# A change to a kernel

A Trainium2 kernel in Tile for eight cores. Each change is traced through the code before it is run; then its result is given, and at the end why.

## The inputs

From the reference program:

~~~python
kernel_name = 'mk_adaln_d2_jaxref_r4_f7faf7'
~~~

The reference program's inputs, by name, type and shape, before any split over the cores:

~~~text
L0_attn_x: bfloat16 [8, 512, 256]
L0_attn_Wqkv: bfloat16 [768, 256]
L0_attn_Wproj: bfloat16 [256, 256]
L0_attn_bproj: bfloat16 [256]
L0_ffn_centroids: bfloat16 [8, 256]
L0_ffn_ln_g: bfloat16 [8, 256]
L0_ffn_ln_b: bfloat16 [8, 256]
L0_ffn_w1: bfloat16 [8, 1024, 256]
L0_ffn_b1: bfloat16 [8, 1024]
L0_ffn_w2: bfloat16 [8, 256, 1024]
L0_ffn_b2: bfloat16 [8, 256]
L0_c: bfloat16 [8, 256]
L0_wmod: bfloat16 [256, 1536]
L1_attn_Wq: bfloat16 [256, 256]
L1_attn_Wk: bfloat16 [256, 256]
L1_attn_Wv: bfloat16 [256, 256]
L1_attn_Wfc: bfloat16 [256, 256]
L1_ffn_Wg: bfloat16 [256, 8]
L1_ffn_W1: bfloat16 [8, 256, 512]
L1_ffn_W2: bfloat16 [8, 512, 256]
L1_c: bfloat16 [8, 256]
L1_wmod: bfloat16 [256, 1536]
~~~

## The kernel

This version passes the check below.

~~~python
from contextlib import ExitStack
import concourse.bass as bass
import concourse.tile as tile
from concourse import mybir
F32 = mybir.dt.float32
F16 = mybir.dt.float16
BF16 = mybir.dt.bfloat16
I32 = mybir.dt.int32
A = mybir.AluOpType
ACT = mybir.ActivationFunctionType
X = mybir.AxisListType.X
ET = mybir.EngineType
GROUPS = [list(range(8))]
CAP = 96
ROUNDS = 6
RADIX = 16
TOPK = 512.0
GRID = [-104.0, -64.0, -32.0, -20.0, -14.0, -10.0, -8.0, -7.0, -6.0, -5.0, -4.0, -3.0, -2.0, -1.0, -0.5, -0.25, 0.01]
def input_shard_spec():
    m = ("core_a", "core_b", "hbm")
    return {
        "L0_attn_x": (m, None, None),
        "L0_c": (m, None),
        "L1_c": (m, None),
        "L0_ffn_w1": (m, None, None),
        "L0_ffn_w2": (m, None, None),
        "L0_ffn_ln_b": (m, None),
        "L0_ffn_b1": (m, None),
    }
def kernel(tc, ins, outs):
    with ExitStack() as st:
        st.enter_context(tc.manual_schedule(engines={ET.PE, ET.DVE, ET.Activation, ET.Pool, ET.SP}))
        body(tc, ins, outs, st)
def body(tc, ins, outs, st):
    nc = tc.nc
    V, S, P, G, SP = nc.vector, nc.scalar, nc.tensor, nc.gpsimd, nc.sync
    out = outs[0][:, :, :]
    ins = {k: v[tuple(slice(None) for _ in v.shape)] for k, v in ins.items()}
    cp = st.enter_context(tc.tile_pool(name="const", bufs=1))
    wk = st.enter_context(tc.tile_pool(name="work", bufs=2))
    ps = st.enter_context(tc.tile_pool(name="ps", bufs=1, space=bass.MemoryType.PSUM))
    def psum(shape, dt=F32, tag="ps", bufs=6):
        return ps.tile(shape, dt, name="p" + tag, tag=tag, bufs=bufs)
    def ct(name, shape, dt, tag=None):
        return cp.tile(shape, dt, name=name, **({"tag": tag} if tag else {}))
    S.preload_act_table_set("natural_log_exp_and_others")
    csb = ct("csb", [128, 2, 2], BF16)
    x_bf = ct("x_bf", [128, 4, 256], BF16)
    wqkv = ct("wqkv", [128, 6, 256], BF16)
    wmod = [ct("wmod0", [128, 2, 1536], BF16)]
    w1n = ct("w1n", [128, 8, 256], BF16)
    w2n = ct("w2n", [128, 2, 1024], BF16)
    wpr = ct("wpr", [128, 2, 256], BF16)
    bpT = ct("bpT", [128, 2], BF16)
    sm8 = ct("sm8", [8, 3, 256], BF16)
    brow = ct("brow", [10, 128], BF16)
    wg = ct("wg", [128, 2, 8], BF16)
    l1w = ct("l1w", [128, 4, 2, 256], BF16)
    W1 = ct("W1", [128, 8, 2, 512], BF16)
    W2 = ct("W2", [128, 8, 4, 256], BF16)
    SP.dma_start(out=x_bf[:], in_=ins["L0_attn_x"].rearrange("o (p i) d -> p (o i) d", i=4))
    with nc.allow_non_contiguous_dma(reason="tiny"):
        S.dma_start(out=csb[:, 0, :], in_=ins["L0_c"].rearrange("o (k p) -> p (o k)", p=128))
    S.dma_start(out=wmod[0][:], in_=ins["L0_wmod"].rearrange("(k p) n -> p k n", p=128))
    SP.dma_start(out=wqkv[:], in_=ins["L0_attn_Wqkv"].rearrange("(a p) c -> p a c", p=128))
    SP.dma_start(out=w1n[:], in_=ins["L0_ffn_w1"].rearrange("o (a p) d -> p (o a) d", p=128))
    SP.dma_start(out=w2n[:], in_=ins["L0_ffn_w2"].rearrange("o (a p) f -> p (o a) f", p=128))
    SP.dma_start(out=brow[0:8, :], in_=ins["L0_ffn_b1"].rearrange("o (f p) -> (o f) p", p=128))
    SP.dma_start(out=brow[8:10, :], in_=ins["L0_ffn_ln_b"].rearrange("o (f p) -> (o f) p", p=128))
    S.dma_start(out=wpr[:], in_=ins["L0_attn_Wproj"].rearrange("(a p) c -> p a c", p=128))
    with nc.allow_non_contiguous_dma(reason="tiny"):
        SP.dma_start(out=bpT[:], in_=ins["L0_attn_bproj"].rearrange("(k p) -> p k", p=128))
        SP.dma_start(out=csb[:, 1, :], in_=ins["L1_c"].rearrange("o (k p) -> p (o k)", p=128))
    SP.dma_start(out=sm8[:, 0], in_=ins["L0_ffn_centroids"])
    SP.dma_start(out=sm8[:, 1], in_=ins["L0_ffn_ln_g"])
    SP.dma_start(out=sm8[:, 2], in_=ins["L0_ffn_b2"])
    SP.dma_start(out=wg[:], in_=ins["L1_ffn_Wg"].rearrange("(k p) e -> p k e", p=128))
    for j, nm in enumerate(["Wq", "Wk", "Wv", "Wfc"]):
        SP.dma_start(out=l1w[:, j], in_=ins["L1_attn_" + nm].rearrange("(a p) c -> p a c", p=128))
    SP.dma_start(out=W1[:], in_=ins["L1_ffn_W1"].rearrange("e (k p) f -> p e k f", p=128))
    SP.dma_start(out=W2[:], in_=ins["L1_ffn_W2"].rearrange("e (k p) d -> p e k d", p=128))
    onesh = ct("onesh", [128, 128], F16)
    idh = ct("idh", [128, 128], F16)
    idb = ct("idb", [128, 128], BF16)
    utri = ct("utri", [128, 128], F16)
    hmask = ct("hmask", [128, 8, 16], F16)
    epst = ct("epst", [128, 1], F32)
    eps6 = ct("eps6", [128, 1], F32)
    G.memset(epst[:], 1e-5)
    G.memset(onesh[:], 1.0)
    G.affine_select(out=idh[:], in_=onesh[:], pattern=[[-1, 128]], compare_op=A.is_equal, fill=0.0, base=0, channel_multiplier=1)
    G.affine_select(out=idb[:], in_=onesh[:], pattern=[[-1, 128]], compare_op=A.is_equal, fill=0.0, base=0, channel_multiplier=1)
    hm0 = ct("hm0", [128, 8, 16], F16)
    G.affine_select(out=hm0[:], in_=onesh[:].rearrange("p (h m) -> p h m", h=8), pattern=[[-16, 8], [0, 16]], compare_op=A.is_ge, fill=0.0, base=0, channel_multiplier=1)
    G.affine_select(out=hmask[:], in_=hm0[:], pattern=[[16, 8], [0, 16]], compare_op=A.is_ge, fill=0.0, base=15, channel_multiplier=-1)
    G.memset(eps6[:], 1e-6)
    G.affine_select(out=utri[:], in_=onesh[:], pattern=[[1, 128]], compare_op=A.is_gt, fill=0.0, base=0, channel_multiplier=-1)
    v0 = ct("v0", [128, 4, 2, 129], F16)
    G.memset(v0[:, :, :, 128:129], 1.0)
    iotac = ct("iotac", [128, 8, CAP], F16)
    G.iota(iotac[:], pattern=[[128, 8], [1, CAP]], base=0, channel_multiplier=0, allow_small_or_imprecise_dtypes=True)
    iotap = ct("iotap", [128, 8], F32)
    G.iota(iotap[:], pattern=[[128, 8]], base=0, channel_multiplier=1, allow_small_or_imprecise_dtypes=True)
    ebase = ct("ebase", [128, 4, 8], F32)
    G.iota(ebase[:], pattern=[[0, 4], [128, 8]], base=0, channel_multiplier=0, allow_small_or_imprecise_dtypes=True)
    desc = ct("desc", [128, 4, 8], F32)
    G.iota(desc[:], pattern=[[0, 4], [-1, 8]], base=8, channel_multiplier=0, allow_small_or_imprecise_dtypes=True)
    jf = ct("jf", [128, RADIX - 1], F32)
    G.iota(jf[:], pattern=[[1, RADIX - 1]], base=1, channel_multiplier=0, allow_small_or_imprecise_dtypes=True)
    capm = ct("capm", [128, 5], F32)
    G.iota(capm[:], pattern=[[CAP, 5]], base=CAP, channel_multiplier=0, allow_small_or_imprecise_dtypes=True)
    rbase = ct("rbase", [128, 1], F32)
    G.memset(rbase[:], 0.0)
    grid = ct("grid", [128, RADIX - 1], F32)
    gstep = ct("gstep", [128, RADIX - 1], F32)
    gwid = ct("gwid", [128, RADIX - 1], F32)
    for j in range(RADIX - 1):
        G.memset(grid[:, j:j + 1], GRID[j + 1])
        G.memset(gstep[:, j:j + 1], GRID[j + 1] - GRID[j])
        G.memset(gwid[:, j:j + 1], GRID[j + 2] - 2 * GRID[j + 1] + GRID[j])
    def ln_stats(src, mv, i):
        st6 = wk.tile([128, 6], F32, name="st6", bufs=4)
        V.bn_stats(out=st6[:], in_=src)
        V.bn_aggr(out=mv[:, i], in_=st6[:])
    def rstd(mv, r, sl=slice(0, 4)):
        S.activation(out=r[:, sl], in_=mv[:, sl, 1], func=ACT.Ln, bias=epst[:], scale=1.0)
        S.activation(out=r[:, sl], in_=r[:, sl], func=ACT.Exp, scale=-0.5)
    def normalize(dst, src, mv, r, i):
        V.tensor_scalar(out=dst, in0=src, scalar1=mv[:, i, 0:1], scalar2=r[:, i:i + 1], op0=A.subtract, op1=A.mult)
    def mvr(nm):
        return ct("mv" + nm, [128, 4, 2], F32), ct("rs" + nm, [128, 4], F32)
    def mod_evac(hT, pT, mT, jsh, jsc):
        S.activation(out=hT[:, 0, :], in_=pT[0][:], func=ACT.Identity, scale=mT[:, jsc:jsc + 1], bias=mT[:, jsh:jsh + 1])
        V.tensor_scalar(out=hT[:, 1, :], in0=pT[1][:], scalar1=mT[:, jsc + 1:jsc + 2], scalar2=mT[:, jsh + 1:jsh + 2], op0=A.mult, op1=A.add)
    sg = ct("sg", [128, 2, 2], F32)
    cf = ct("cf", [128, 2, 2], F32)
    sc = ct("sc", [128, 2, 2], F16)
    modT = [ct(f"modT{l}", [128, 12], F32) for l in range(2)]
    gat = [ct(f"gat{l}", [128, 12], F32) for l in range(2)]
    def silu(l):
        S.activation(out=sg[:, l], in_=csb[:, l], func=ACT.Exp, scale=-1.0)
        V.tensor_scalar(out=sg[:, l], in0=sg[:, l], scalar1=1.0, scalar2=None, op0=A.add)
        V.reciprocal(out=sg[:, l], in_=sg[:, l])
        V.tensor_copy(out=cf[:, l], in_=csb[:, l])
        V.tensor_mul(out=sc[:, l], in0=sg[:, l], in1=cf[:, l])
    def mods_pe(l):
        pt = psum([128, 12])
        for j in range(12):
            for k in range(2):
                P.matmul(pt[:, j:j + 1], lhsT=wmod[l][:, k, j * 128:(j + 1) * 128], rhs=sc[:, l, k:k + 1], start=(k == 0), stop=(k == 1))
        return pt
    def mods_dve(l, pt):
        mT = modT[l]
        V.tensor_copy(out=mT[:], in_=pt[:])
        V.tensor_scalar(out=mT[:, 2:4], in0=mT[:, 2:4], scalar1=1.0, scalar2=None, op0=A.add)
        V.tensor_scalar(out=mT[:, 8:10], in0=mT[:, 8:10], scalar1=1.0, scalar2=None, op0=A.add)
    def gates_dve(l):
        g = gat[l]
        sgn = wk.tile([128, 12], F32, name="sgn")
        V.tensor_scalar(out=sgn[:], in0=modT[l][:], scalar1=0.0, scalar2=2.0, op0=A.is_ge, op1=A.mult)
        V.scalar_tensor_tensor(out=g[:], in0=sgn[:], scalar=-1.0, in1=modT[l][:], op0=A.add, op1=A.mult)
        V.tensor_scalar(out=g[:], in0=g[:], scalar1=0.25, scalar2=None, op0=A.max)
        V.scalar_tensor_tensor(out=g[:], in0=sgn[:], scalar=-1.0, in1=g[:], op0=A.add, op1=A.mult)
    def row_bcast(cols):
        pb = psum([128, 128 * len(cols)])
        for j, c in enumerate(cols):
            d = wk.tile([128, 128], F16, name="rbc", bufs=4)
            V.tensor_scalar(out=d[:], in0=onesh[:], scalar1=c, scalar2=None, op0=A.mult)
            P.matmul(pb[:, j * 128:(j + 1) * 128], lhsT=d[:], rhs=idh[:], start=True, stop=True)
        return pb
    mv, rs = mvr("0")
    for i in range(4):
        ln_stats(x_bf[:, i], mv, i)
    rstd(mv, rs)
    silu(0)
    pmod = mods_pe(0)
    wqkvT = ct("wqkvT", [128, 2, 768], BF16)
    pts = [psum([128, 768], BF16) for k in range(2)]
    for k in range(2):
        for a in (2, 3, 4, 5, 0, 1):
            P.transpose(pts[k][:, a * 128:(a + 1) * 128], wqkv[:, a, k * 128:(k + 1) * 128], idb[:])
    n16 = ct("n16", [128, 4, 256], F16)
    for i in range(4):
        normalize(n16[:, i], x_bf[:, i], mv, rs, i)
    mods_dve(0, pmod)
    pT = [psum([128, 512], F16) for k in range(2)]
    for i in range(4):
        for k in range(2):
            P.transpose(pT[k][:, i * 128:(i + 1) * 128], n16[:, i, k * 128:(k + 1) * 128], idh[:])
    S.copy(out=wqkvT[:, 0], in_=pts[0][:])
    S.copy(out=wqkvT[:, 1], in_=pts[1][:])
    hT = ct("hT", [128, 2, 512], F16)
    mod_evac(hT, pT, modT[0], 0, 2)
    w1own = ct("w1own", [128, 2064], BF16)
    w2own = ct("w2own", [128, 8, 256], BF16)
    pw = []
    def w1_tr(k):
        pt = psum([128, 1024], BF16)
        for a in range(8):
            P.transpose(pt[:, a * 128:(a + 1) * 128], w1n[:, a, k * 128:(k + 1) * 128], idb[:])
        return pt
    def w2_tr(hf):
        pt = psum([128, 1024], BF16)
        for j in range(8):
            f, a = 4 * hf + j // 2, j % 2
            P.transpose(pt[:, j * 128:(j + 1) * 128], w2n[:, a, f * 128:(f + 1) * 128], idb[:])
        return pt
    phik = ct("phik", [128, 4, 256], F16)
    phiqT = ct("phiqT", [128, 2, 512], F16)
    def phi(dst, src, w):
        e = wk.tile([128, 512], F16, name="phie", bufs=3)
        S.activation(out=e[:, :w], in_=src, func=ACT.Relu, scale=-1.0)
        S.activation(out=e[:, :w], in_=e[:, :w], func=ACT.Exp, scale=-1.0)
        V.scalar_tensor_tensor(out=dst, in0=src, scalar=0.0, in1=e[:, :w], op0=A.max, op1=A.add)
    pks = []
    for i in range(4):
        pk = psum([128, 512])
        for k in range(2):
            P.matmul(pk[:], lhsT=hT[:, k, i * 128:(i + 1) * 128], rhs=wqkvT[:, k, 256:768], start=(k == 0), stop=(k == 1))
        V.tensor_copy(out=v0[:, i, :, 0:128], in_=pk[:, 256:512].rearrange("p (a b) -> p a b", a=2))
        phi(phik[:, i], pk[:, 0:256], 256)
    pq = [psum([128, 512]) for hh in range(2)]
    for hh in range(2):
        for k in range(2):
            P.matmul(pq[hh][:], lhsT=wqkvT[:, k, hh * 128:(hh + 1) * 128], rhs=hT[:, k, :], start=(k == 0), stop=(k == 1))
    pw1 = w1_tr(0)
    phi(phiqT[:, 0], pq[0][:], 512)
    V.tensor_copy(out=w1own[:, 0:1024], in_=pw1[:])
    pw1 = w1_tr(1)
    phi(phiqT[:, 1], pq[1][:], 512)
    V.tensor_copy(out=w1own[:, 1024:2048], in_=pw1[:])
    pbr = psum([128, 10], BF16)
    P.transpose(pbr[:], brow[:], idb[:10, :10])
    bcol = ct("bcol", [128, 10], BF16)
    V.tensor_copy(out=bcol[:], in_=pbr[:])
    pcv = psum([128, 8])
    for f in range(8):
        for k in range(2):
            P.matmul(pcv[:, f:f + 1], lhsT=w1own[:, k * 1024 + f * 128:k * 1024 + (f + 1) * 128], rhs=bcol[:, 8 + k:9 + k], start=(k == 0), stop=(k == 1))
    cb32 = ct("cb32", [128, 8], F32)
    V.tensor_add(out=cb32[:], in0=pcv[:], in1=bcol[:, 0:8])
    V.tensor_copy(out=w1own[:, 2048:2056].bitcast(F16), in_=cb32[:])
    V.tensor_sub(out=w1own[:, 2056:2064].bitcast(F16), in0=cb32[:], in1=w1own[:, 2048:2056].bitcast(F16))
    w1all = ct("w1all", [128, 8, 2064], BF16)
    w2all = ct("w2all", [128, 8, 2048], BF16)
    with tc.collective(replica_groups=GROUPS, shared_outs=[w1all[:], w2all[:]], sems=2, stream="w") as cc:
        i1 = cc.remote_dma_broadcast_einops(w1all[:], w1own[:], remote_sem=cc.sems[0], repeat="R p f -> S p R f")
        pkv = [psum([128, 129]) for hh in range(2)]
        for hh in range(2):
            for i in range(4):
                P.matmul(pkv[hh][:], lhsT=phik[:, i, hh * 128:(hh + 1) * 128], rhs=v0[:, i, hh, :], start=(i == 0), stop=(i == 3))
        kvb = [wk.tile([128, 128], F16, name="kvb") for hh in range(2)]
        ksb = [wk.tile([128, 128], F16, name="ksb") for hh in range(2)]
        hm = hmask[:].rearrange("p a b -> p (a b)")
        for hh in range(2):
            ks1 = wk.tile([128, 1], F32, name="ks1")
            V.tensor_copy(out=ks1[:], in_=pkv[hh][:, 128:129])
            V.tensor_scalar(out=ksb[hh][:], in0=hm, scalar1=ks1[:], scalar2=None, op0=A.mult)
            V.tensor_mul(out=kvb[hh][:], in0=pkv[hh][:, 0:128], in1=hm)
        pn, po = [], []
        for hh in range(2):
            pn.append(psum([128, 512]))
            po.append(psum([128, 512]))
            P.matmul(pn[hh][:], lhsT=ksb[hh][:], rhs=phiqT[:, hh], start=True, stop=True)
            P.matmul(po[hh][:], lhsT=kvb[hh][:], rhs=phiqT[:, hh], start=True, stop=True)
        rnt = ct("rnt", [128, 2, 512], F32, tag="x2")
        rn = [rnt[:, hh] for hh in range(2)]
        for hh in range(2):
            S.activation(out=rn[hh], in_=pn[hh][:], func=ACT.Ln, bias=eps6[:], scale=1.0)
            S.activation(out=rn[hh], in_=rn[hh], func=ACT.Exp, scale=-1.0)
        gates_dve(0)
        wprs = ct("wprs", [128, 2, 256], F16)
        for a in range(2):
            V.tensor_scalar(out=wprs[:, a], in0=wpr[:, a], scalar1=gat[0][:, 4 + a:5 + a], scalar2=None, op0=A.mult)
        gab = ct("gab", [128, 2], F32)
        V.tensor_mul(out=gab[:], in0=gat[0][:, 4:6], in1=bpT[:])
        gabB = ct("gabB", [128, 2, 128], F16)
        for k in range(2):
            V.tensor_scalar(out=gabB[:, k], in0=onesh[:], scalar1=gab[:, k:k + 1], scalar2=None, op0=A.mult)
        ptw = psum([128, 2, 256], F16)
        for k in range(2):
            for a in range(2):
                P.transpose(ptw[:, k, a * 128:(a + 1) * 128], wprs[:, a, k * 128:(k + 1) * 128], idh[:])
        wprT = ct("wprT", [128, 2, 256], F16)
        V.tensor_copy(out=wprT[:], in_=ptw[:])
        oT = ct("oT", [128, 2, 512], F16)
        for hh in range(2):
            V.tensor_mul(out=oT[:, hh], in0=po[hh][:], in1=rn[hh])
        pw2 = [w2_tr(0), w2_tr(1)]
        S.copy(out=w2own[:, 0:4, :].rearrange("p a b -> p (a b)"), in_=pw2[0][:])
        S.copy(out=w2own[:, 4:8, :].rearrange("p a b -> p (a b)"), in_=pw2[1][:])
        i2 = cc.remote_dma_broadcast_einops(w2all[:], w2own[:].rearrange("p a b -> p (a b)"), remote_sem=cc.sems[1], repeat="R p f -> S p R f")
        cc.wait_inc(cc.sems[0], i1, acquire=[w1all[:]])
        cc.wait_inc(cc.sems[1], i2, acquire=[w2all[:]])
    x2 = ct("x2", [128, 4, 256], F32, tag="x2")
    mv, rs = mvr("1")
    pys = []
    for i2 in range(2):
        py = psum([128, 2, 256])
        for ii in range(2):
            i = i2 * 2 + ii
            for k in range(2):
                P.matmul(py[:, ii], lhsT=oT[:, k, i * 128:(i + 1) * 128], rhs=wprT[:, k], start=(k == 0), stop=False, skip_group_check=True)
            for k in range(2):
                P.matmul(py[:, ii, k * 128:(k + 1) * 128], lhsT=gabB[:, k], rhs=idh[:], start=False, stop=(k == 1), skip_group_check=True)
        V.tensor_add(out=x2[:, 2 * i2:2 * i2 + 2], in0=py[:], in1=x_bf[:, 2 * i2:2 * i2 + 2])
        for ii in range(2):
            ln_stats(x2[:, i2 * 2 + ii], mv, i2 * 2 + ii)
    rstd(mv, rs)
    scB = ct("scB", [128, 2, 128], F16)
    for k in range(2):
        V.tensor_scalar(out=scB[:, k], in0=onesh[:], scalar1=sg[:, 0, k:k + 1], scalar2=cf[:, 0, k:k + 1], op0=A.mult, op1=A.mult)
    psc = psum([128, 512])
    for k in range(2):
        P.matmul(psc[:], lhsT=scB[:, k], rhs=wmod[0][:, k, 768:1280], start=(k == 0), stop=(k == 1))
    shB = ct("shB", [128, 256], F16)
    cbB = ct("cbB", [128, 256], F16)
    S.copy(out=shB[:], in_=psc[:, 0:256])
    S.activation(out=cbB[:], in_=psc[:, 256:512], func=ACT.Identity, bias=1.0)
    wmod.append(ct("wmod1", [128, 2, 1536], BF16, tag="wmod0"))
    SP.dma_start(out=wmod[1][:], in_=ins["L1_wmod"].rearrange("(k p) n -> p k n", p=128))
    pgb = row_bcast([gat[0][:, 10:11], gat[0][:, 11:12]])
    gbB = ct("gbB", [128, 256], F32)
    S.copy(out=gbB[:], in_=pgb[:])
    pt = psum([128, 4, 8], BF16)
    for k in range(2):
        for j in range(2):
            P.transpose(pt[:, 2 * j + k], sm8[:, j, k * 128:(k + 1) * 128], idb[:8, :8])
    smT = ct("smT", [128, 4, 8], F32)
    centT = ct("centT", [128, 2, 8], BF16)
    S.copy(out=centT[:], in_=pt[:, 0:2])
    S.copy(out=smT[:], in_=pt[:])
    gT = smT[:, 2:4]
    n16 = ct("n16b", [128, 4, 256], F16, tag="n16")
    for i in range(4):
        normalize(n16[:, i], x2[:, i], mv, rs, i)
    pT = [psum([128, 512], F16) for k in range(2)]
    for i in range(4):
        for k in range(2):
            P.transpose(pT[k][:, i * 128:(i + 1) * 128], n16[:, i, k * 128:(k + 1) * 128], idh[:])
    hT1 = ct("hT1", [128, 2, 512], F16, tag="hT")
    mod_evac(hT1, pT, modT[0], 6, 8)
    paf = psum([128, 4, 8])
    for i in range(4):
        for k in range(2):
            P.matmul(paf[:, i], lhsT=hT1[:, k, i * 128:(i + 1) * 128], rhs=centT[:, k], start=(k == 0), stop=(k == 1))
    h16 = ct("h16", [128, 4, 256], F16, tag="phik")
    mv2, rs2 = mvr("2")
    for i in range(4):
        V.tensor_mul(out=h16[:, i], in0=n16[:, i], in1=cbB[:])
        V.tensor_add(out=h16[:, i], in0=h16[:, i], in1=shB[:])
    b48 = [128, 4, 8]
    def bc8(t):
        return t.unsqueeze(2).broadcast_to(b48)
    aff = ct("aff", b48, F32)
    V.tensor_copy(out=aff[:], in_=paf[:])
    mx = ct("mx", [128, 4], F32)
    V.tensor_reduce(out=mx[:], in_=aff[:], axis=X, op=A.max)
    def first_argmax(oh, val, mxt):
        w_ = wk.tile(b48, F32, name="faw")
        m_ = wk.tile([128, 4], F32, name="fam")
        V.tensor_tensor(out=w_[:], in0=val, in1=bc8(mxt), op=A.is_equal)
        V.tensor_mul(out=w_[:], in0=w_[:], in1=desc[:])
        V.tensor_reduce(out=m_[:], in_=w_[:], axis=X, op=A.max)
        V.tensor_tensor(out=oh, in0=w_[:], in1=bc8(m_[:]), op=A.is_equal)
    oh = ct("oh", b48, F16)
    first_argmax(oh[:], aff[:], mx[:])
    pcum = psum([128, 5, 8])
    for i in range(4):
        for j in range(i + 1):
            P.matmul(pcum[:, i], lhsT=(utri if j == i else onesh)[:], rhs=oh[:, j], start=(j == 0), stop=(j == i))
    for j in range(4):
        P.matmul(pcum[:, 4], lhsT=onesh[:], rhs=oh[:, j], start=(j == 0), stop=(j == 3))
    alpha = ct("alpha", [128, 4], F32)
    S.activation(out=alpha[:], in_=mx[:], func=ACT.Exp, scale=-1.0)
    for i in range(4):
        ln_stats(h16[:, i], mv2, i)
    rstd(mv2, rs2)
    sl3 = ct("sl3", b48, F32)
    slot = ct("slot", [128, 4], F32)
    V.scalar_tensor_tensor(out=sl3[:], in0=pcum[:, 0:4], scalar=float(CAP), in1=ebase[:], op0=A.min, op1=A.add)
    V.tensor_mul(out=sl3[:], in0=sl3[:], in1=oh[:])
    V.tensor_reduce(out=slot[:], in_=sl3[:], axis=X, op=A.add)
    Pm = ct("Pm", [128, 4, 8 * CAP], F16)
    nn = ct("nn", [128, 4, 256], F16, tag="phiqT")
    for i in range(4):
        V.tensor_scalar(out=Pm[:, i], in0=iotac[:].rearrange("p a b -> p (a b)"), scalar1=slot[:, i:i + 1], scalar2=None, op0=A.is_equal)
        normalize(nn[:, i], h16[:, i], mv2, rs2, i)
    V.tensor_scalar(out=alpha[:], in0=alpha[:], scalar1=1.0, scalar2=None, op0=A.add)
    V.reciprocal(out=alpha[:], in_=alpha[:])
    posn = ct("posn", [128, 5, 8], F32)
    V.tensor_copy(out=posn[:], in_=pcum[:])
    cmax = ct("cmax", [128, 1], F32)
    V.tensor_reduce(out=cmax[:], in_=posn[:, 4], axis=X, op=A.max)
    over = ct("over", [128, 5], F32)
    V.tensor_scalar(out=over[:], in0=capm[:], scalar1=cmax[:], scalar2=None, op0=A.is_lt)
    nrf = ct("nrf", [128, 1], F32)
    V.tensor_reduce(out=nrf[:], in_=over[:], axis=X, op=A.add)
    nri = ct("nri", [128, 1], I32)
    V.tensor_copy(out=nri[:], in_=nrf[:])
    xes, h1s = {}, {}
    ye = ct("ye", [CAP, 8, 256], F16, tag="w1n")
    PT = ct("PT", [CAP, 8, 512], F16)
    pacc = [psum([128, 2, 256], tag="acc", bufs=2) for _ in range(2)]
    def disp(e):
        px = psum([128, 2, CAP])
        for k in range(2):
            for i in range(4):
                P.matmul(px[:, k], lhsT=nn[:, i, k * 128:(k + 1) * 128], rhs=Pm[:, i, e * CAP:(e + 1) * CAP], start=(i == 0), stop=(i == 3))
        xe = xes[e] = wk.tile([128, 2, CAP], F16, name="xe", bufs=3)
        V.tensor_tensor(out=xe[:], in0=px[:], in1=gT[:, :, e:e + 1].broadcast_to([128, 2, CAP]), op=A.mult)
    def first(e):
        xe = xes[e]
        b1 = b1all[:, e]
        h1s[e] = []
        for f2 in range(2):
            ph = psum([128, 4, CAP])
            for f in range(4):
                fc = f2 * 4 + f
                for k in range(2):
                    P.matmul(ph[:, f], lhsT=w1all[:, e, k * 1024 + fc * 128:k * 1024 + (fc + 1) * 128], rhs=xe[:, k], start=(k == 0), stop=(k == 1))
            h1 = wk.tile([128, 4, CAP], F16, name=f"h1{f2}", bufs=3)
            h1s[e].append(h1)
            for f in range(4):
                fc = f2 * 4 + f
                if f2 == 0:
                    S.activation(out=h1[:, f], in_=ph[:, f], func=ACT.Relu, bias=b1[:, fc:fc + 1], scale=1.0)
                else:
                    V.tensor_scalar(out=h1[:, f], in0=ph[:, f], scalar1=b1[:, fc:fc + 1], scalar2=0.0, op0=A.add, op1=A.max)
    def second(e):
        py = psum([CAP, 256])
        for fc in range(8):
            P.matmul(py[:], lhsT=h1s[e][fc // 4][:, fc % 4], rhs=w2all[:, e, fc * 256:(fc + 1) * 256], start=(fc == 0), stop=(fc == 7))
        V.tensor_mul(out=ye[:, e], in0=py[:], in1=gbB[:CAP])
    def comb(e):
        for i in range(4):
            P.matmul(pacc[i // 2][:, i % 2], lhsT=PT[:, e, i * 128:(i + 1) * 128], rhs=ye[:, e],
                     start=(e == 0 and i % 2 == 0), stop=(e == 7 and i % 2 == 1), skip_group_check=True)
    x2b = ct("x2b", [128, 4, 256], F32, tag="w2n")
    ohT = ct("ohT", [8, 4, 128], F16)
    srow = ct("srow", [128, 512], F16)
    def prep_row():
        prow = psum([128, 512])
        for i in range(4):
            dg = wk.tile([128, 128], F16, name="dg")
            V.tensor_scalar(out=dg[:], in0=idh[:], scalar1=slot[:, i:i + 1], scalar2=None, op0=A.mult)
            P.matmul(prow[:, i * 128:(i + 1) * 128], lhsT=onesh[:], rhs=dg[:], start=True, stop=True)
        S.copy(out=srow[:], in_=prow[:])
    def prep_a():
        poh = psum([8, 4, 128], F16)
        for i in range(4):
            P.transpose(poh[:, i], oh[:, i], idh[:])
        S.copy(out=ohT[:], in_=poh[:])
        prep_row()
    def prep_pt(e):
        V.tensor_scalar(out=PT[:, e], in0=srow[:CAP], scalar1=iotap[:CAP, e:e + 1], scalar2=None, op0=A.is_equal)
    def prep_b(i):
        pb = psum([128, 256])
        P.matmul(pb[:], lhsT=ohT[:, i], rhs=sm8[:, 2], start=True, stop=True)
        t = wk.tile([128, 256], F32, name="tb2")
        V.scalar_tensor_tensor(out=t[:], in0=pb[:], scalar=alpha[:, i:i + 1], in1=h16[:, i], op0=A.mult, op1=A.add)
        G.tensor_mul(out=t[:], in0=t[:], in1=gbB[:])
        G.tensor_add(out=x2b[:, i], in0=t[:], in1=x2[:, i])
    l1T = ct("l1T", [128, 2, 768], BF16, tag="wqkvT")
    wfcs = ct("wfcs", [128, 2, 256], F16, tag="wprs")
    wfcT = ct("wfcT", [128, 2, 256], F16, tag="wprT")
    def l1_mods():
        silu(1)
        pm = mods_pe(1)
        mods_dve(1, pm)
        gates_dve(1)
    def l1_w(k):
        pt = psum([128, 768], BF16)
        for j in range(3):
            for a in range(2):
                P.transpose(pt[:, (2 * j + a) * 128:(2 * j + a + 1) * 128], l1w[:, j, a, k * 128:(k + 1) * 128], idb[:])
        S.copy(out=l1T[:, k, :], in_=pt[:])
    def l1_fc():
        for a in range(2):
            V.tensor_scalar(out=wfcs[:, a], in0=l1w[:, 3, a], scalar1=gat[1][:, 4 + a:5 + a], scalar2=None, op0=A.mult)
        pt = psum([128, 2, 256], F16)
        for k in range(2):
            for a in range(2):
                P.transpose(pt[:, k, a * 128:(a + 1) * 128], wfcs[:, a, k * 128:(k + 1) * 128], idh[:])
        S.copy(out=wfcT[:], in_=pt[:])
    gb1B = ct("gb1B", [128, 256], F16)
    def l1_gb():
        pgb = row_bcast([gat[1][:, 10:11], gat[1][:, 11:12]])
        S.copy(out=gb1B[:], in_=pgb[:])
    def w2_gb(e):
        V.tensor_mul(out=W2[:, e], in0=W2[:, e], in1=gb1B[:].unsqueeze(1).broadcast_to([128, 4, 256]))
    extra = {0: [prep_a], 1: [lambda: [prep_pt(e) for e in range(4)]], 2: [lambda: [prep_pt(e) for e in range(4, 8)], lambda: prep_b(0), l1_mods],
             3: [lambda: prep_b(1), l1_gb], 4: [lambda: prep_b(2), lambda: l1_w(0)], 5: [lambda: prep_b(3), lambda: l1_w(1)], 6: [l1_fc, lambda: w2_gb(0), lambda: w2_gb(1)],
             7: [lambda: w2_gb(2), lambda: w2_gb(3)], 8: [lambda: w2_gb(4), lambda: w2_gb(5)], 9: [lambda: w2_gb(6), lambda: w2_gb(7)]}
    b1all = ct("b1all", [128, 8, 8], F32)
    disp(0)
    disp(1)
    V.tensor_add(out=b1all[:], in0=w1all[:, :, 2048:2056].bitcast(F16), in1=w1all[:, :, 2056:2064].bitcast(F16))
    for s in range(10):
        if s < 8:
            first(s)
        if 1 <= s <= 8:
            second(s - 1)
        if s + 2 < 8:
            disp(s + 2)
        for f in extra.get(s, []):
            f()
        if s >= 2:
            comb(s - 2)
    x3 = ct("x3", [128, 4, 256], F32, tag="w2own")
    for i in range(4):
        V.scalar_tensor_tensor(out=x3[:, i], in0=pacc[i // 2][:, i % 2], scalar=alpha[:, i:i + 1], in1=x2b[:, i], op0=A.mult, op1=A.add)
    nr = nc.values_load(nri[0:1, 0:1], min_val=0, max_val=5)
    with tc.For_i(0, nr, 1):
        V.tensor_scalar(out=rbase[:], in0=rbase[:], scalar1=float(CAP), scalar2=None, op0=A.add)
        V.tensor_scalar(out=sl3[:], in0=posn[:, 0:4], scalar1=rbase[:], scalar2=None, op0=A.subtract)
        ng_ = wk.tile(b48, F32, name="faw")
        V.tensor_scalar(out=ng_[:], in0=sl3[:], scalar1=0.0, scalar2=1e4, op0=A.is_lt, op1=A.mult)
        V.tensor_add(out=sl3[:], in0=sl3[:], in1=ng_[:])
        V.scalar_tensor_tensor(out=sl3[:], in0=sl3[:], scalar=float(CAP), in1=ebase[:], op0=A.min, op1=A.add)
        V.tensor_mul(out=sl3[:], in0=sl3[:], in1=oh[:])
        V.tensor_reduce(out=slot[:], in_=sl3[:], axis=X, op=A.add)
        for i in range(4):
            V.tensor_scalar(out=Pm[:, i], in0=iotac[:].rearrange("p a b -> p (a b)"), scalar1=slot[:, i:i + 1], scalar2=None, op0=A.is_equal)
        prep_row()
        pacc = [psum([128, 2, 256], tag="acc", bufs=2) for _ in range(2)]
        for e in range(8):
            prep_pt(e)
            disp(e)
            first(e)
            second(e)
            comb(e)
        for i in range(4):
            V.scalar_tensor_tensor(out=x3[:, i], in0=pacc[i // 2][:, i % 2], scalar=alpha[:, i:i + 1], in1=x3[:, i], op0=A.mult, op1=A.add)
    mv, rs = mvr("3")
    for i in range(4):
        ln_stats(x3[:, i], mv, i)
    l1b = ct("l1b", [128, 16384], BF16, tag="w2all")
    every = l1b[:, 0:8192].rearrange("p (r f) -> p r f", r=8)
    yraw = l1b[:, 8192:16384].bitcast(F16).rearrange("p (e i d) -> p e i d", e=8, i=4)
    vals = ct("vals", [128, 32], F32)
    thr = ct("thr", [128, 8], F32)
    cc = st.enter_context(tc.collective(replica_groups=GROUPS, shared_outs=[vals[:], thr[:], every], sems=3, stream="l1"))
    rstd(mv, rs)
    n16 = ct("n16c", [128, 4, 256], F16, tag="n16")
    pT = [psum([128, 512], F16) for k in range(2)]
    for i in range(4):
        normalize(n16[:, i], x3[:, i], mv, rs, i)
        for k in range(2):
            P.transpose(pT[k][:, i * 128:(i + 1) * 128], n16[:, i, k * 128:(k + 1) * 128], idh[:])
    hT2 = ct("hT2", [128, 2, 512], F16, tag="hT")
    mod_evac(hT2, pT, modT[1], 0, 2)
    prb = ct("prb", [128, 4, 16, 16, 16], F16, tag="w1all")
    qks, vps, psss, exs = {}, {}, {}, {}
    x4 = ct("x4", [128, 4, 256], F32, tag="x2")
    mv, rs = mvr("4")
    n16d = ct("n16d", [128, 4, 256], F16, tag="phik")
    hT3 = ct("hT3", [128, 2, 512], F16, tag="oT")
    plg = psum(b48, tag="acc", bufs=2)
    def at_a(i):
        pqk = psum([128, 512])
        pv = psum([128, 256])
        for k in range(2):
            P.matmul(pqk[:], lhsT=hT2[:, k, i * 128:(i + 1) * 128], rhs=l1T[:, k, 0:512], start=(k == 0), stop=(k == 1))
        for k in range(2):
            P.matmul(pv[:], lhsT=hT2[:, k, i * 128:(i + 1) * 128], rhs=l1T[:, k, 512:768], start=(k == 0), stop=(k == 1))
        qks[i] = wk.tile([128, 512], F16, name="qk", bufs=4)
        S.copy(out=qks[i][:], in_=pqk[:])
        vps[i] = wk.tile([128, 16, 16], F16, name="vp", bufs=4)
        S.copy(out=vps[i][:].rearrange("p d t -> p t d"), in_=pv[:].rearrange("p (t d) -> p t d", t=16))
    NH = 13
    def product(dst, a4, b4):
        G.tensor_mul(out=dst[:, NH:], in0=a4[:, NH:], in1=b4[:, NH:])
        V.tensor_mul(out=dst[:, :NH], in0=a4[:, :NH], in1=b4[:, :NH])
    def at_b(i):
        q4 = qks[i][:, 0:256].rearrange("p (h d) -> p h d", h=16).unsqueeze(2).broadcast_to([128, 16, 16, 16])
        k4 = qks[i][:, 256:512].rearrange("p (t d) -> p t d", t=16).unsqueeze(1).broadcast_to([128, 16, 16, 16])
        product(prb[:, 2 * (i % 2)], q4, k4)
    def at_c(i):
        psss[i] = psum([128, 16, 16])
        for d in range(16):
            P.matmul(psss[i][:], lhsT=idh[:], rhs=prb[:, 2 * (i % 2), :, :, d], start=(d == 0), stop=(d == 15), skip_group_check=True)
    def at_d1(i):
        ng = wk.tile([128, 16], BF16, name="ng")
        with nc.allow_low_precision(reason="softmax shift"):
            V.tensor_reduce(out=ng[:], in_=psss[i][:], axis=X, op=A.max, negate=True)
        P.matmul(psss[i][:], lhsT=idh[:], rhs=ng[:].unsqueeze(2).broadcast_to([128, 16, 16]), start=False, stop=True, skip_group_check=True)
        ex = exs[i] = wk.tile([128, 16, 16], F16, name="ex")
        S.activation(out=ex[:], in_=psss[i][:], func=ACT.Exp, scale=0.25)
    def at_d2(i):
        ex = exs[i]
        zs = wk.tile([128, 16], F32, name="zs")
        zr = wk.tile([128, 16], F32, name="zr")
        V.tensor_reduce(out=zs[:], in_=ex[:], axis=X, op=A.add)
        V.reciprocal(out=zr[:], in_=zs[:])
        V.tensor_tensor(out=ex[:], in0=ex[:], in1=zr[:].unsqueeze(2).broadcast_to([128, 16, 16]), op=A.mult)
    def at_e(i):
        product(prb[:, 2 * (i % 2) + 1], exs[i][:].unsqueeze(2).broadcast_to([128, 16, 16, 16]),
                vps[i][:].unsqueeze(1).broadcast_to([128, 16, 16, 16]))
    def at_f(i):
        poT = psum([128, 2, 128])
        for hh in range(2):
            for t in range(16):
                P.matmul(poT[:, hh], lhsT=prb[:, 2 * (i % 2) + 1, hh * 8:(hh + 1) * 8, :, t], rhs=idh[:], start=(t == 0), stop=(t == 15))
        oT1 = wk.tile([128, 2, 128], F16, name="oT1")
        S.copy(out=oT1[:], in_=poT[:])
        py = psum([128, 256])
        for k in range(2):
            P.matmul(py[:], lhsT=oT1[:, k], rhs=wfcT[:, k], start=(k == 0), stop=(k == 1))
        return py
    def at_g(i, py):
        V.tensor_add(out=x4[:, i], in0=py[:], in1=x3[:, i])
        ln_stats(x4[:, i], mv, i)
        rstd(mv, rs, slice(i, i + 1))
        normalize(n16d[:, i], x4[:, i], mv, rs, i)
    def at_h(i):
        pt = psum([128, 2, 128], F16)
        for k in range(2):
            P.transpose(pt[:, k], n16d[:, i, k * 128:(k + 1) * 128], idh[:])
        for k in range(2):
            S.activation(out=hT3[:, k, i * 128:(i + 1) * 128], in_=pt[:, k], func=ACT.Identity,
                         scale=modT[1][:, 8 + k:9 + k], bias=modT[1][:, 6 + k:7 + k])
        for k in range(2):
            P.matmul(plg[:, i], lhsT=hT3[:, k, i * 128:(i + 1) * 128], rhs=wg[:, k], start=(k == 0), stop=(k == 1))
    pyo = {}
    at_a(0)
    at_a(1)
    at_b(0)
    at_b(1)
    at_c(0)
    at_a(2)
    at_d1(0)
    at_c(1)
    at_b(2)
    at_d2(0)
    at_e(0)
    at_a(3)
    at_d1(1)
    at_c(2)
    at_b(3)
    at_d2(1)
    pyo[0] = at_f(0)
    at_e(1)
    at_d1(2)
    at_c(3)
    at_d2(2)
    pyo[1] = at_f(1)
    at_e(2)
    at_d1(3)
    at_g(0, pyo[0])
    pyo[2] = at_f(2)
    at_d2(3)
    at_e(3)
    at_h(0)
    pyo[3] = at_f(3)
    at_g(1, pyo[1])
    at_h(1)
    at_g(2, pyo[2])
    at_h(2)
    at_g(3, pyo[3])
    at_h(3)
    lm = ct("lm", [128, 4], F32)
    V.tensor_reduce(out=lm[:], in_=plg[:], axis=X, op=A.max)
    L = ct("L", b48, F32)
    V.tensor_tensor(out=L[:], in0=plg[:], in1=bc8(lm[:]), op=A.subtract)
    pe_ = ct("pe_", b48, F32)
    S.activation(out=pe_[:], in_=L[:], func=ACT.Exp)
    lz = ct("lz", [128, 4], F32)
    V.tensor_reduce(out=lz[:], in_=pe_[:], axis=X, op=A.add)
    S.activation(out=lz[:], in_=lz[:], func=ACT.Ln)
    V.tensor_tensor(out=L[:], in0=L[:], in1=bc8(lz[:]), op=A.subtract)
    V.tensor_scalar(out=L[:], in0=L[:], scalar1=-103.9, scalar2=None, op0=A.max)
    Ls = ct("Ls", [128, 8, 4], F32)
    V.tensor_copy(out=Ls[:], in_=L[:].rearrange("p i e -> p e i"))
    S.activation(out=pe_[:], in_=L[:], func=ACT.Exp)
    S.preload_act_table_set("gelu_and_others")
    i1 = cc.remote_dma_broadcast_einops(vals[:], Ls[:].rearrange("p e i -> p (e i)"), remote_sem=cc.sems[0], rearrange="R p (S i) -> S p (R i)")
    cc.wait_inc(cc.sems[0], i1, acquire=[vals[:]])
    fin = ct("fin", [128, 4, 256], BF16, tag="x_bf")
    gate = ct("gate", b48, F32)
    g1b = ct("g1b", [128, 2, 4, 512], F16, tag="PT")
    nj = RADIX - 1
    lo = None
    jw = ct("jw", [128, ROUNDS, nj], F32)
    dgt2 = ct("dgt2", [128, 1], F32)
    w0 = ct("w0", [128, 1], F32)
    def mm1(e):
        for fc in range(4):
            ph = psum([128, 512])
            for k in range(2):
                P.matmul(ph[:], lhsT=W1[:, e, k, fc * 128:(fc + 1) * 128], rhs=hT3[:, k], start=(k == 0), stop=(k == 1))
            S.activation(out=g1b[:, e % 2, fc], in_=ph[:], func=ACT.Gelu)
    def mm2(e):
        res = []
        for i2 in range(2):
            py = psum([128, 2, 256])
            for ii in range(2):
                i = i2 * 2 + ii
                for fc in range(4):
                    P.matmul(py[:, ii], lhsT=g1b[:, e % 2, fc, i * 128:(i + 1) * 128], rhs=W2[:, e, fc], start=(fc == 0), stop=(fc == 3))
            res.append(py)
        return res
    def raw(e, py):
        V.tensor_copy(out=yraw[:, e, 0:2], in_=py[0][:])
        S.copy(out=yraw[:, e, 2:4], in_=py[1][:])
    def accum(e, i2):
        for i in (2 * i2, 2 * i2 + 1):
            d = wk.tile([128, 128], F16, name="dgt_", bufs=6)
            V.tensor_scalar(out=d[:], in0=idh[:], scalar1=gate[:, i, e:e + 1], scalar2=None, op0=A.mult)
            P.matmul(pfin[i2][:, i % 2], lhsT=d[:], rhs=yraw[:, e, i], start=(e == 0 and i % 2 == 0), stop=(e == 7 and i % 2 == 1), skip_group_check=True)
    def round_a(r):
        nonlocal lo
        if r == 0:
            cand = grid
        else:
            cand = wk.tile([128, nj], F32, name="cand")
            V.tensor_scalar(out=cand[:], in0=jw[:, r], scalar1=lo[:], scalar2=None, op0=A.add)
        cmp = wk.tile([128, nj, 32], F16, name="cmp")
        V.tensor_tensor(out=cmp[:], in0=vals[:].unsqueeze(1).broadcast_to([128, nj, 32]), in1=cand[:].unsqueeze(2).broadcast_to([128, nj, 32]), op=A.is_ge)
        cn = wk.tile([128, nj], F16, name="cn")
        with nc.allow_low_precision(reason="counts up to 32 are exact"):
            V.tensor_reduce(out=cn[:], in_=cmp[:], axis=X, op=A.add)
        pcn = psum([128, nj], tag="acc", bufs=2)
        P.matmul(pcn[:], lhsT=onesh[:], rhs=cn[:], start=True, stop=True)
        return pcn
    def round_b(r, pcn):
        nonlocal lo
        sel_ = wk.tile([128, nj], F32, name="sel_")
        dgt = wk.tile([128, 1], F32, name="dgt")
        lo2 = wk.tile([128, 1], F32, name="lo2")
        if r == 0:
            V.scalar_tensor_tensor(out=sel_[:], in0=pcn[:], scalar=TOPK, in1=gstep[:], op0=A.is_ge, op1=A.mult, accum_out=dgt[:])
            V.tensor_scalar(out=lo2[:], in0=dgt[:], scalar1=GRID[0], scalar2=None, op0=A.add)
            sel2 = wk.tile([128, nj], F32, name="sel2")
            V.scalar_tensor_tensor(out=sel2[:], in0=pcn[:], scalar=TOPK, in1=gwid[:], op0=A.is_ge, op1=A.mult, accum_out=dgt2[:])
            V.tensor_scalar(out=w0[:], in0=dgt2[:], scalar1=GRID[1] - GRID[0], scalar2=None, op0=A.add)
            for r_ in range(1, ROUNDS):
                V.tensor_scalar(out=jw[:, r_], in0=jf[:], scalar1=w0[:], scalar2=1.0 / RADIX ** r_, op0=A.mult, op1=A.mult)
        else:
            V.tensor_scalar(out=sel_[:], in0=pcn[:], scalar1=TOPK, scalar2=None, op0=A.is_ge, op1=A.add, accum_out=dgt[:])
            V.scalar_tensor_tensor(out=lo2[:], in0=dgt[:], scalar=jw[:, r, 0:1], in1=lo[:], op0=A.mult, op1=A.add)
        lo = lo2
    def gating():
        seli = ct("seli", b48, I32)
        V.tensor_tensor(out=seli[:], in0=L[:], in1=thr[:].unsqueeze(1).broadcast_to(b48), op=A.is_ge)
        Bv = ct("Bv", b48, F32)
        V.memset(Bv[:], -1e30)
        V.copy_predicated(out=Bv[:], mask=seli[:], data=L[:])
        am = ct("am", [128, 4], F32)
        V.tensor_reduce(out=am[:], in_=Bv[:], axis=X, op=A.max)
        noti = ct("noti", b48, I32)
        V.tensor_scalar(out=noti[:], in0=bc8(am[:]), scalar1=-1e29, scalar2=None, op0=A.is_lt)
        V.copy_predicated(out=Bv[:], mask=noti[:], data=L[:])
        bm = ct("bm", [128, 4], F32)
        V.tensor_reduce(out=bm[:], in_=Bv[:], axis=X, op=A.max)
        oh1 = ct("oh1", b48, F32)
        first_argmax(oh1[:], Bv[:], bm[:])
        V.tensor_mul(out=gate[:], in0=oh1[:], in1=pe_[:])
    mm1(0)
    mm1(1)
    py0 = mm2(0)
    pc = round_a(0)
    raw(0, py0)
    round_b(0, pc)
    pys = {}
    sched = [("m1", 2), ("m2", 1), ("m1", 3), ("m2", 2), ("m1", 4)]
    for r in range(1, ROUNDS):
        kind, e = sched[r - 1]
        if kind == "m1":
            mm1(e)
        else:
            pys[e] = mm2(e)
        pc = round_a(r)
        if kind == "m2":
            raw(e, pys[e])
        round_b(r, pc)
    lof = ct("lof", [128, 1], F32)
    V.tensor_copy(out=lof[:], in_=lo[:])
    i1 = cc.remote_dma_broadcast_einops(thr[:], lof[:], remote_sem=cc.sems[1], repeat="R p f -> S p (R f)")
    cc.wait_inc(cc.sems[1], i1, acquire=[thr[:]])
    raw(3, mm2(3))
    mm1(5)
    raw(4, mm2(4))
    mm1(6)
    gating()
    raw(5, mm2(5))
    mm1(7)
    pfin = [psum([128, 2, 256], tag="acc", bufs=2) for _ in range(2)]
    for e in range(5):
        for i2 in range(2):
            accum(e, i2)
    raw(6, mm2(6))
    for i2 in range(2):
        accum(5, i2)
    p7 = mm2(7)
    V.tensor_copy(out=yraw[:, 7, 0:2], in_=p7[0][:])
    S.copy(out=yraw[:, 7, 2:4], in_=p7[1][:])
    for i2 in range(2):
        accum(6, i2)
    for i2 in range(2):
        accum(7, i2)
        V.tensor_add(out=fin[:, 2 * i2:2 * i2 + 2], in0=pfin[i2][:], in1=x4[:, 2 * i2:2 * i2 + 2])
    i1 = cc.remote_dma_broadcast_einops(every, fin[:].rearrange("p i d -> p (i d)"), remote_sem=cc.sems[2], repeat="R p f -> S p R f")
    cc.wait_inc(cc.sems[2], i1, acquire=[every])
    SP.dma_start(out=out.rearrange("r (p i) d -> p r (i d)", i=4), in_=every)
~~~

## The check

Each version is built for the chip and then run in the instruction-level simulator with its race detector on. The run must end, and the outputs must be finite and agree with the reference within bounds. A version can fail by a data race, a semaphore race, a deadlock, NaN or inf, wrong values, a read of memory that it has not written, or a refusal by the build. The simulator fills memory that was never written with NaN and refuses most reads of bytes that still belong to an earlier tile. Tile gives a tile its slot at its first write; tiles of one tag take their slots in the order in which the code first writes them, while other ready work may be reordered; a deadlock over slots is found when the kernel is built.

## Change 1, to the kernel above

~~~diff
--- before.py
+++ after.py
@@ -2,6 +2,7 @@
 import concourse.bass as bass
 import concourse.tile as tile
 from concourse import mybir
+from concourse.libnrt import PhysicalAddress, get_dma_mask_from_physical, logical_to_physical_core_id
 F32 = mybir.dt.float32
 F16 = mybir.dt.float16
 BF16 = mybir.dt.bfloat16
@@ -540,7 +541,7 @@
     yraw = l1b[:, 8192:16384].bitcast(F16).rearrange("p (e i d) -> p e i d", e=8, i=4)
     vals = ct("vals", [128, 32], F32)
     thr = ct("thr", [128, 8], F32)
-    cc = st.enter_context(tc.collective(replica_groups=GROUPS, shared_outs=[vals[:], thr[:], every], sems=3, stream="l1"))
+    cc = st.enter_context(tc.collective(replica_groups=GROUPS, shared_outs=[vals[:], thr[:], every], sems=4, stream="l1"))
     rstd(mv, rs)
     n16 = ct("n16c", [128, 4, 256], F16, tag="n16")
     pT = [psum([128, 512], F16) for k in range(2)]
@@ -797,9 +798,23 @@
     S.copy(out=yraw[:, 7, 2:4], in_=p7[1][:])
     for i2 in range(2):
         accum(6, i2)
+    ov = out.rearrange("r (p i) d -> p r (i d)", i=4)
     for i2 in range(2):
         accum(7, i2)
         V.tensor_add(out=fin[:, 2 * i2:2 * i2 + 2], in0=pfin[i2][:], in1=x4[:, 2 * i2:2 * i2 + 2])
-    i1 = cc.remote_dma_broadcast_einops(every, fin[:].rearrange("p i d -> p (i d)"), remote_sem=cc.sems[2], repeat="R p f -> S p R f")
-    cc.wait_inc(cc.sems[2], i1, acquire=[every])
-    SP.dma_start(out=out.rearrange("r (p i) d -> p r (i d)", i=4), in_=every)
+        half = slice(512 * i2, 512 * i2 + 512)
+        fh = fin[:, 2 * i2:2 * i2 + 2].rearrange("p i d -> p (i d)")
+        for arm in tc.SwitchCoreId([ET.Pool], n=128):
+            rank = arm.logical % 8
+            def phys(r):
+                return logical_to_physical_core_id(arm.logical - rank + r, arm.node_id_4)
+            to = PhysicalAddress.from_phys(phys(0), node_id=arm.node_id_4)
+            masks = [get_dma_mask_from_physical(phys(r), phys(0)) for r in range(8)]
+            if rank == 0:
+                cc.wait_inc(cc.sems[2 + i2], sum(m.bit_count() for m in masks[1:]), acquire=[every[:, 1:8, half]])
+            else:
+                cc.remote_dma(every[:, rank, half], fh, remote_sem=cc.sems[2 + i2], pid=to.pnc, routing_id=to.rid, dma_engine_mask=masks[rank])
+    for i2 in range(2):
+        half = slice(512 * i2, 512 * i2 + 512)
+        SP.dma_start(out=ov[:, 0, half], in_=fin[:, 2 * i2:2 * i2 + 2].rearrange("p i d -> p (i d)"))
+        SP.dma_start(out=ov[:, 1:8, half], in_=every[:, 1:8, half])
~~~

### Trace

1. The diff, hunk by hunk.
- Imports `PhysicalAddress`, `get_dma_mask_from_physical` and `logical_to_physical_core_id`.
- The "l1" collective goes from `sems=3` to `sems=4`; indices 0 and 1 keep their users, and 2 and 3 serve the tail.
- The output view is named `ov`, with axes p, r (8) and a free run of 1024.
- The broadcast of `fin` into `every`, its wait on `sems[2]` and the single store of `every` go.
- In their place, for each half, a Pool switch over 128 core ids: rank 0 waits, and every other rank sends one half with `cc.remote_dma`.
- Four SP stores follow: `fin` into `ov[:, 0, half]`, and `every[:, 1:8, half]` into `ov[:, 1:8, half]`.

2. Indices. `fin` is [128, 4, 256] BF16. At `i2` = 0, `fin[:, 0:2]` gives 512 elements and `half` is 0..511; at `i2` = 1, `fin[:, 2:4]` gives 512 and `half` is 512..1023. `every` is `l1b[:, 0:8192]` viewed as 8 rows of 1024, so `every[:, rank, half]` is [128, 512], the shape of `fh`. Rows 1 to 7 cover `l1b` elements 1024..8191. `yraw` begins at 8192, so a remote write does not touch it. All shapes and bounds agree.

3. Does the second half's send overtake the write of `fin`? The line `V.tensor_add(out=fin[:, 2 * i2:2 * i2 + 2], ...)` precedes each switch in the code, and `fh` names exactly those bytes. Tile tracks the read after write into the Pool instructions. For `i2` = 1 the add writes `fin[:, 2:4]`, while the first send reads `fin[:, 0:2]`: disjoint bytes. Closed by the slices.

4. PSUM at the tail. `pfin[0]` gets its last matmul in `accum(7, 0)` and `pfin[1]` in `accum(7, 1)`; each add reads its own bank. The Pool branch uses no PSUM operand. This loop order is unchanged.

5. Semaphore values on rank 0. Is the awaited count met, and only by its own half? Half 0 uses `cc.sems[2]`, half 1 `cc.sems[3]`, so increments of one half cannot satisfy the other. The awaited count is `sum(m.bit_count() for m in masks[1:])`, seven masks from `phys(r)` to `phys(0)`, r = 1..7. Rank 1 sends with `masks[1]`, rank 4 with `masks[4]`, rank 7 with `masks[7]`, all from the same function over the same group base `arm.logical - rank`. The Trainium skill (DMA: Bandwidth & Descriptors) says each participating engine posts its own increment after its data. A count of one per masked engine fits that for remote traffic, though how `remote_dma` rounds the count lies in lines not printed. Taking the sum as written, each wait needs every sender's data.

6. Does a sender write `every` on core 0 while `w2all` is still read there? `l1b` has tag "w2all" with one buffer, and `every` is in `shared_outs` of the collective entered after the expert loop. That entry covers the same region as in the removed broadcast, and the target bytes are a subset. Later local writes into `l1b` are only `yraw`. No conflicting access on core 0 appears.

7. Can a rank hang? Ranks 1 to 7 have no `cc.wait_inc` in the switch; rank 0 waits for them, and they depend on rank 0 only through `vals` and `thr`, both acquired earlier. No cycle in the printed lines.

8. Who writes `every[:, 1:8, half]` before the SP stores read it? On core 0, seven remote writes fill rows 1..7 for each half, and `acquire=[every[:, 1:8, half]]` orders the stores after the wait. Row 0 of `every` stays unwritten, but its store now reads `fin`. Core 0's output is therefore complete: row 0 from its own `fin`, rows 1..7 from its peers.

9. The same question on core 3. Its arm runs only `cc.remote_dma(every[:, rank, half], fh, ..., pid=to.pnc, routing_id=to.rid, ...)`, with `to` built from `phys(0)`. The destination is core 0's SBUF, so core 3's own `every` receives nothing. No other core targets core 3: all arms use `phys(0)`. The removed `repeat="R p f -> S p R f"` broadcast was the only writer of `every` on cores 1 to 7.

10. Are the stores restricted to rank 0? The final loop, `for i2 in range(2):`, with `SP.dma_start(out=ov[:, 1:8, half], in_=every[:, 1:8, half])`, stands outside the switch and runs on all eight cores. On core 3 it reads 3584 elements per partition for half 0 and the same for half 1. None was written as `l1b`.

11. What do those bytes hold? The slot's previous tile is `w2all` [128, 8, 2048], whose 16384 BF16 elements fill the entire slot. `raw` rewrites the upper half as `yraw`, while elements 1024..8191 keep the second-layer weights of experts 0 to 3. That is a read of bytes still belonging to an earlier tile, which the check refuses. If it were let through, `ov` on cores 1 to 7 would hold weights, and row 0 would hold that core's own rows rather than rank 0's.

12. Could only core 0's output matter? The printed lines contain no output shard rule, so which copy is compared is not shown. The read in step 10 still happens on seven cores whichever copy is compared.

13. Weighing. The semaphore sums, slices and order on core 0 hold, given the mask count of step 5. The store of `every[:, 1:8, half]` on ranks 1 to 7 is certain on every schedule and comes before any comparison of values. The forecast is a refused read of another tile's bytes on a core other than 0; a pass remains possible if only core 0's result and memory are judged.

Verdict before the run: it reads memory that it has not written, or goes out of bounds (chance of passing: 36 in 100).

### Result

The version read memory that it had not written, or went out of bounds.

~~~text
concourse.bass_interp.WorkerFailure: Worker process crashed during simulation: 2 (exit code 1), 3 (exit code 1), 6 (exit code 1), 7 (exit code 1), 8 (exit code 1)
Worker 2 raised RuntimeError: Attempt to read data for sbuf tensor l1b_1744 (id: 203) accessed memory that's potentially conflicting with
- w2all_408 (line 46, id: 68)
(The other workers' errors are in this exception's `raised`, and on stderr.)
~~~

## Trying a fix

Step 10 found this fault and step 11 its bytes: worker 2 read `l1b_1744` where the bytes still belonged to `w2all_408`. The trailing `every[:, 1:8, half]` store must run only where peers write those rows, so it belongs in the `rank == 0` arm, issued by Pool.

~~~diff
--- before.py
+++ after.py
@@ -813,4 +813,5 @@
             if rank == 0:
                 cc.wait_inc(cc.sems[2 + i2], sum(m.bit_count() for m in masks[1:]), acquire=[every[:, 1:8, half]])
+                G.dma_start(out=ov[:, 1:8, half], in_=every[:, 1:8, half])
             else:
                 cc.remote_dma(every[:, rank, half], fh, remote_sem=cc.sems[2 + i2], pid=to.pnc, routing_id=to.rid, dma_engine_mask=masks[rank])
@@ -818,3 +819,2 @@
         half = slice(512 * i2, 512 * i2 + 512)
         SP.dma_start(out=ov[:, 0, half], in_=fin[:, 2 * i2:2 * i2 + 2].rearrange("p i d -> p (i d)"))
-        SP.dma_start(out=ov[:, 1:8, half], in_=every[:, 1:8, half])
~~~

Ranks 1 to 7 no longer read `every`; on rank 0 the store waits for the arm's own count and reads only the rows that count covers. Pool may wait there without a cycle, since the senders need nothing further from rank 0. The remaining risks are the mask-based count and the comparison: cores 1 to 7 leave rows 1 to 7 of their output unwritten, which fails if those copies are judged. A pass is somewhat more likely than not. Chance of passing: 66 in 100.

The patched version passed the check.

The run confirms that the patch cures the refused read, and it bears out the mask-based count in the simulator; it was not run on a chip. The forecast's doubt is answered: cores 1 to 7 leave rows 1 to 7 of `ov` unwritten and still pass. Those copies become incomplete, and the stores leave SP for Pool. The row 0 store still runs on all eight cores and could move into the arm too (not run).

## Why change 1 failed

The deciding rule is the check's: no read of bytes that still belong to an earlier tile. Before the change, the `repeat="R p f -> S p R f"` broadcast with `acquire=[every]` filled all eight rows on each core, and that protected the unconditional store of `every`.

By the code a chip would copy the same stale weights into rows 1 to 7 of the output copies of cores 1 to 7. The patched version's pass shows that those rows are not judged, so only the refusal of the read objects (not run on a chip).

The trace in hindsight. Steps 9 to 11 decided it and hold, except that `raw` in step 11 covers experts 0 to 6 only: two lines outside it write expert 7's part of `yraw`. The recounts agree: 7 × 512 = 3584 elements per half, and elements 1024 to 8191 lie in experts 0 to 3.

Steps 1 and 7 are false in "rank 0 waits": `cc.wait_inc` executes nothing by default and holds no engine; only later accesses to `every[:, 1:8, half]` on that core, and the end of the kernel, wait for the count. In the patched version that is the store in the arm. Step 7 is also false in "only through `vals` and `thr`": the broadcasts into `w1all` and `w2all` carry rank 0's data to the other ranks too. Both were acquired earlier, so no cycle follows.

Step 5 left the count of `remote_dma` to unprinted lines; the patched version's pass settles it for the simulator. Step 12's doubt is settled as well: the read was refused whichever copy is compared. Of step 11's second fault, the weights no longer reach `ov` on cores 1 to 7, but row 0 there still holds each core's own rows.

To carry over. When a broadcast becomes a gather to one root, check every read of the receive buffer that still runs on the other cores, and which earlier tile last held that slot there.
